# Audio token embedding, hash-bucketed attention and routed LoRA experts

A Trainium2 kernel in raw Bass, and a series of changes to it. Each change is traced through the code, then its result is given.

The kernel first walks 16 groups of 512 tokens: the tensor engine projects them, the vector and gpsimd engines normalise them, the scalar engine applies Gelu, and the query parts, value rows and bucket codes go to DRAM. It then runs attention over 16 pairs of heads with 128 steps per pair: the tensor engine forms scores in PSUM, the vector engine scales 1536 columns by `coeff`, the scalar engine exponentiates, and gpsimd adds the near and far parts of the last 512 columns. The results accumulate in `acc`, are copied, transposed, divided by their denominators in `attended` and added into `hidden`. A last pass over the groups routes and applies the experts. Ordering between engines, and much of the ordering within one, comes from hand-counted semaphores, several of which start above zero because memsets increment them.

## The inputs

The reference program's inputs, by name, type and shape:

~~~text
x: float32 [2, 327680]
L0_tok_W: float32 [256, 80]
L0_tok_b: float32 [256]
L0_tok_ln_gamma: float32 [256]
L0_tok_ln_beta: float32 [256]
L0_attn_Wq: float32 [256, 256]
L0_attn_bq: float32 [256]
L0_attn_Wv: float32 [256, 256]
L0_attn_bv: float32 [256]
L0_attn_hyperplanes: float32 [17, 6]
L0_ffn_base_w: float32 [256, 256]
L0_ffn_base_b: float32 [256]
L0_ffn_lora_A: float32 [8, 256, 16]
L0_ffn_lora_B: float32 [8, 16, 256]
L0_ffn_router_w: float32 [8, 256]
L0_ffn_router_b: float32 [8]
~~~

## The kernel

This version passes the check below. Parts that the changes do not touch are left out, as marked.

~~~python
import concourse.bass as bass
from concourse import mybir
from contextlib import ExitStack
FP32, BF16, FP16, INT32 = mybir.dt.float32, mybir.dt.bfloat16, mybir.dt.float16, mybir.dt.int32
ALU = mybir.AluOpType
ACT = mybir.ActivationFunctionType
AX = mybir.AxisListType
BATCH, SEQ, FRAME, HID = 2, 4096, 80, 256
HEADS, DH, BITS = 16, 16, 6
BUCKETS = 1 << BITS
EXPERTS, RANK = 8, 16
TOKENS = BATCH * SEQ
P = 128
GROUP = 512
SUB = GROUP // P
GROUPS = TOKENS // GROUP
FB = HID // P
TT = SEQ // P
HALF = 2048
CHUNK = 1024
MULT = 1536
EXPD = HALF - MULT
BANK = 512
ALL_HEADS = BATCH * HEADS
STEPS = 2 * (SEQ // HALF) * TT
HEAD_STEPS = STEPS // 2
LN_EPS = 1e-5
LORA_SCALE = 2.0
QS = 4.0
SCORE = 1.0 / (QS * QS * HID ** 0.5)
FAR, NEAR = float(BUCKETS - 2), float(BUCKETS - 1)
SAFE = 1700.0
KEEP_5_BITS = -(1 << 19)
BIG = 30720.0
C_SLOTS, P_SLOTS, N_SLOTS = 3, 4, 2
class Steps:
    def __init__(self, eng, sem, base):
        self.eng, self.sem, self.base, self.n = eng, sem, base, 0
    def mark(self, ins):
        ins.then_inc(self.sem, 1)
        self.n += 1
        return self.n
    def wait(self, n):
        self.eng.wait_ge(self.sem, self.base + n)
def audio_tower(nc, x_t, w_tok, gamma, beta, wq_t, bq, wv_t, bv, hyper, hyper_b, base_w_t, base_b, lora_a, lora_b,
                router_t, router_b, eye, powers, head_ones, bucket_of, expert_rows, out, force_general=False):
    q_parts = nc.dram_tensor("q_parts", (2, HID, TOKENS), FP16).ap()
    v_rows = nc.dram_tensor("v_rows", (TOKENS, HID), FP32).ap()
    code_rows = nc.dram_tensor("code_rows", (HEADS, TOKENS), BF16).ap()
    norm_rows = nc.dram_tensor("norm_rows", (HEADS, TOKENS), FP32).ap()
    nu_rows = nc.dram_tensor("nu_rows", (HEADS, BATCH, SEQ), FP16).ap()
    with ExitStack() as ctx:
        def sb(name, shape, dt):
            return ctx.enter_context(nc.sbuf_tensor(name, shape, dt))
        def sem(name):
            return ctx.enter_context(nc.semaphore(name))
# ... lines 57 to 97 left out
        def scratch(at, n, shape=None):
            v = flat[:, at:at + n]
            return v.rearrange("p (a b) -> p a b", b=shape) if shape else v
        def narrow(at, n, rows, dt):
            return coeff[0:rows, :, :].rearrange("p a b -> p (a b)")[:, at:at + n].bitcast(dt)
# ... lines 103 to 140 left out
        psum = ctx.enter_context(nc.psum_tensor("psum", [P, 8 * BANK], FP32))
        def banks(a, n, shape=None, rows=P):
            v = psum[0:rows, a * BANK:(a + n) * BANK]
            return v.rearrange("p (a b) -> p a b", b=shape) if shape else v
# ... lines 145 to 206 left out
        masked_ready = sem("masked_ready")
        scaled = sem("scaled")
        masked_exp = sem("masked_exp")
        mixed = sem("mixed")
        probs_ready = sem("probs_ready")
        probs_used = sem("probs_used")
        acc_copied = sem("acc_copied")
        acc_turned = sem("acc_turned")
        acc_free = sem("acc_free")
        att_steps = sem("att_steps")
        key_hots = sem("key_hots")
        f_x2 = sem("f_x2")
# ... lines 219 to 232 left out
        WEIGHT_LOADS = 18
        HEAD_LOADS = 15
        PIECE = 512
        PIECES = SEQ // PIECE + 4
        block = ctx.enter_context(nc.Block())
        def lag(eng, s, value):
            if not (isinstance(value, int) and value <= 0):
                eng.wait_ge(s, value)
        def over_groups(eng, body):
            body(0)
            with eng.Fori(1, GROUPS) as g:
                body(g)
        @block.sync
        def _(sp):
            n = 0
            for dst, src in (
                (wtok_sb[:, :], w_tok),
                (gamma_sb[:, :], gamma.rearrange("(a n) -> a n", a=1).broadcast_to((P, HID))),
                (beta_sb[:, :], beta.rearrange("(a n) -> a n", a=1).broadcast_to((P, HID))),
                (wq_sb[:, :, :], wq_t.rearrange("(c p) n -> p c n", p=P)),
                (wv_sb[:, :, :], wv_t.rearrange("(c p) n -> p c n", p=P)),
                (base_sb[:, :, :], base_w_t.rearrange("(c p) n -> p c n", p=P)),
# ... lines 255 to 267 left out
                sp.dma_start(dst, src).then_inc(weights_in, 16)
                n += 1
            assert n == WEIGHT_LOADS
            sp.wait_ge(consts_set, 1)
            for h in range(HEADS):
                f, r = divmod(h * DH, P)
                sp.dma_start(plane_sb[r:r + DH, f, h * BITS:(h + 1) * BITS], hyper[0:DH, :]).then_inc(planes_in, 16)
                sp.dma_start(plane_b[h * BITS:(h + 1) * BITS, :], hyper_b).then_inc(planes_in, 16)
            sp.wait_ge(consts_set, 3)
            def group(g):
                lag(sp, tok_ready, g)
                sp.dma_start(x_in[0:FRAME, :], x_t[:, bass.ds(g * GROUP, GROUP)]).then_inc(x_loaded, 16)
                def leave(g):
                    sp.wait_ge(v_ready, g + 1)
                    sp.wait_ge(q16_ready, g + 1)
                    sp.wait_ge(norm_ready, g + 1)
                    sp.dma_start(v_rows[bass.ds(g * GROUP, GROUP), :].rearrange("(k p) c -> p k c", p=P), v_sb).then_inc(v_stored, 16)
                    for part in range(2):
                        sp.dma_start(q_parts[part, :, bass.ds(g * GROUP, GROUP)].rearrange("(f p) s -> p f s", p=P), q16[part]).then_inc(q_stored, 16)
                    sp.dma_start(norm_rows[:, bass.ds(g * GROUP, GROUP)], norm_sb[:, :]).then_inc(norm_stored, 16)
                    sp.wait_ge(codes_ready, g + 1)
                    sp.dma_start(code_rows[:, bass.ds(g * GROUP, GROUP)], code_sb[:, :]).then_inc(code_stored, 16)
                leave(g)
            over_groups(sp, group)
            sp.wait_ge(norm_stored, 16 * GROUPS)
            sp.wait_ge(v_stored, 16 * GROUPS)
            sp.wait_ge(q_stored, 32 * GROUPS)
            sp.wait_ge(code_stored, 16 * GROUPS)
            for b in range(BATCH):
                sp.dma_start(norms[b * HEADS:(b + 1) * HEADS, :], norm_rows[:, b * SEQ:(b + 1) * SEQ]).then_inc(norms_in, 16)
            def operand_rows(k_dst, q_dst, h16, off, s):
                for i in range(4):
                    for dst, part in ((k_dst, i // 2), (q_dst, i % 2)):
                        sp.dma_start(dst[DH * i:DH * (i + 1), :],
                                     q_parts[part, bass.ds(h16, DH), bass.ds(off, SEQ)]).then_inc(s, 16)
            sp.wait_ge(flag_ready, 1)
            wide = sp.value_load(flag[0:1, 0:1], min_val=0, max_val=1)
            with sp.If(wide < 1):
                sp.wait_ge(nu_ready, 1)
                for b in range(BATCH):
                    sp.dma_start(nu_rows[:, b, :], nu16[b * HEADS:(b + 1) * HEADS, :]).then_inc(nu_stored, 16)
                sp.wait_ge(nu_stored, 16 * BATCH)
            with sp.Else():
                with sp.Fori(0, BATCH) as b:
                    with sp.Fori(0, HEADS) as local:
                        h = b * HEADS + local
                        sp.wait_ge(gen_nu, h + 1)
                        operand_rows(k_op[0], q_op[0], local * DH, b * SEQ, gen_in)
                        sp.wait_ge(gen_nu, h + 2)
                        sp.dma_start(nu_rows[bass.ds(local, 1), bass.ds(b, 1), :].rearrange("a b (i p) -> (a b i) p", p=P), nu_t16[:, :]).then_inc(nu_stored, 16)
                sp.wait_ge(nu_stored, 16 * ALL_HEADS)
            def load_head(b, local, odd, first=False):
                h = b * HEADS + local
                s = head_in[odd]
                if not first:
                    sp.wait_ge(probs_used, (h - 1) * HEAD_STEPS + P_SLOTS)
                operand_rows(k_op[odd], q_op[odd], local * DH, b * SEQ, s)
                for i in range(4):
                    sp.dma_start(q_near[odd][DH * i:DH * (i + 1), :, :],
                                 q_parts[i % 2, bass.ds(local * DH, DH), bass.ds(b * SEQ, SEQ)].rearrange("d (a s) -> d a s", a=2)[:, :, MULT:HALF]).then_inc(s, 16)
                sp.dma_start(codes[odd][:, :], code_rows[bass.ds(local, 1), bass.ds(b * SEQ, SEQ)].broadcast_to((P, SEQ))).then_inc(s, 16)
                sp.dma_start(v_op[odd][:, :, 0:DH],
                             v_rows[bass.ds(b * SEQ, SEQ), bass.ds(local * DH, DH)].rearrange("(i p) d -> p i d", p=P)).then_inc(s, 16)
                lag(sp, shift_rows, h * PIECES)
                sp.dma_start(nu_b[P // 2:P, :], nu_rows[bass.ds(local, 1), bass.ds(b, 1), :].rearrange("a b s -> (a b) s").broadcast_to((P // 2, SEQ))).then_inc(s, 16)
            load_head(0, 0, 0, first=True)
            load_head(0, 1, 1, first=True)
            with sp.Fori(1, HEADS // 2) as pair:
                for odd in range(2):
                    load_head(0, pair * 2 + odd, odd)
            with sp.Fori(0, HEADS // 2) as pair:
                for odd in range(2):
                    load_head(1, pair * 2 + odd, odd)
            def out_group(g):
                sp.wait_ge(f_out, g + 1)
                sp.dma_start(out[bass.ds(g * GROUP, GROUP), :].rearrange("(k p) c -> p k c", p=P), out_sb).then_inc(stored, 16)
            with sp.Fori(0, GROUPS) as g:
                out_group(g)
            sp.wait_ge(stored, 16 * GROUPS)
        @block.gpsimd
        def _(pool):
            pool.memset(plane_sb[:, :, :], 0.0).then_inc(consts_set, 1)
            pool.memset(neg_half[:, :], -0.5).then_inc(consts_set, 1)
            pool.memset(x_in[:, :], 1.0).then_inc(consts_set, 1)
            pool.memset(ones_row, 1.0).then_inc(consts_set, 1)
            pool.wait_ge(consts_set, 4)
            pool.wait_ge(weights_in, 16 * WEIGHT_LOADS)
            def inv_sqrt(n):
                pool.wait_ge(var_ready, n)
                pool.tensor_tensor(rstd[:, :], var_e[:, :], neg_half[:, :], ALU.pow).then_inc(rstd_ready, 1)
            def group(g):
                inv_sqrt(g * 2 + 1)
                pool.wait_ge(y_ready, g + 1)
                pool.tensor_tensor(y, y, gamma_sb[:, :].unsqueeze(1).broadcast_to((P, SUB, HID)), ALU.mult).then_inc(gained, 1)
                pool.wait_ge(gained, g + 1)
                pool.tensor_tensor(y, y, beta_sb[:, :].unsqueeze(1).broadcast_to((P, SUB, HID)), ALU.add).then_inc(affine_ready, 1)
                inv_sqrt(g * 2 + 2)
            over_groups(pool, group)
            up = slice(P // 2, P)
            def piece(h, odd, i):
                if i < SEQ // PIECE:
                    to = q_op[odd][up, i * PIECE:(i + 1) * PIECE]
                    pool.tensor_tensor(to, to, nu_b[up, i * PIECE:(i + 1) * PIECE], ALU.mult).then_inc(shift_rows, 1)
                else:
                    c, far = divmod(i - SEQ // PIECE, 2)
                    std = q_op[odd][up, c * HALF + MULT:(c + 1) * HALF]
                    if far:
                        pool.tensor_tensor(std, std, far_add[up, c, :], ALU.add).then_inc(shift_rows, 1)
                    else:
                        pool.tensor_tensor(q_near[odd][up, c, :], q_near[odd][up, c, :], std, ALU.add).then_inc(shift_rows, 1)
                pool.wait_ge(shift_rows, h * PIECES + (i + 1))
            pool.wait_ge(onehots, 1)
            for i in range(PIECES):
                piece(0, 0, i)
            with pool.Fori(0, BATCH) as b:
                with pool.Fori(0, HEADS // 2) as p:
                    pair = b * (HEADS // 2) + p
                    for n in range(STEPS):
                        pool.wait_ge(masked_exp, pair * (2 * STEPS) + (2 * n + 4))
                        to = work[:, n % P_SLOTS, MULT:HALF]
                        pool.tensor_tensor(to, to, near_p[:, n % N_SLOTS, :], ALU.add).then_inc(mixed, 1)
                        if 20 <= n < 20 + PIECES:
                            pool.wait_ge(mixed, pair * STEPS + (n + N_SLOTS + 1))
                            if n == 20:
                                pool.wait_ge(onehots, pair * 2 + 2)
                            piece(pair * 2 + 1, 1, n - 20)
                        if HEAD_STEPS + 20 <= n < HEAD_STEPS + 20 + PIECES:
                            with pool.If(pair < ALL_HEADS // 2 - 1):
                                pool.wait_ge(mixed, pair * STEPS + (n + N_SLOTS + 1))
                                if n == HEAD_STEPS + 20:
                                    pool.wait_ge(onehots, pair * 2 + 3)
                                piece(pair * 2 + 2, 0, n - HEAD_STEPS - 20)
            with pool.Fori(0, GROUPS) as g:
                inv_sqrt(g + 2 * GROUPS + 1)
        @block.scalar
        def _(act):
            act.wait_ge(weights_in, 16 * WEIGHT_LOADS)
            def group(g):
                act.wait_ge(affine_ready, g + 1)
                act.activation(hidden[:, bass.ds(g * SUB, SUB), :], y, ACT.Gelu).then_inc(gelu_ready, 1)
                act.wait_ge(x1t_psum, g + 1)
                act.activation(x1t, xtp, ACT.Copy).then_inc(x1t_ready, 1)
                act.wait_ge(q_psum, g + 1)
                for f in range(FB):
                    act.activation(q32[:, f, :], qp[:, f, :], ACT.Identity, bias=bq_sb[:, f:f + 1]).then_inc(q32_ready, 1)
                act.wait_ge(q32_ready, g * FB + FB)
                act.activation(sq, q32, ACT.Square, scale=QS).then_inc(sq_ready, 1)
                act.wait_ge(v_psum, g + 1)
                lag(act, v_stored, g * 16)
                act.activation(v_sb, vp, ACT.Copy).then_inc(v_ready, 1)
            over_groups(act, group)
            act.wait_ge(peak_ready, 1)
            act.activation(mids, norms, ACT.Sqrt, scale=peak[:, 0:1]).then_inc(mids_ready, 1)
            def copy_acc(rounds, half):
                act.wait_ge(probs_used, rounds * TT + P_SLOTS + TT)
                act.wait_ge(acc_turned, rounds + 1)
                act.activation(att_sb[:, half, :], acc[half], ACT.Copy).then_inc(acc_copied, 1)
            with act.Fori(0, ALL_HEADS // 2) as pair:
                for n in range(STEPS):
                    act.wait_ge(probs_used, pair * STEPS + (n + 1))
                    act.wait_ge(mixed, pair * STEPS + (n + 1))
                    act.wait_ge(masked_ready, pair * STEPS + (n + 1))
                    act.activation(work[:, n % P_SLOTS, MULT:HALF], x_far, ACT.Exp, scale=FAR * SCORE).then_inc(masked_exp, 1)
                    act.activation(near_p[:, n % N_SLOTS, :], x_near, ACT.Exp, scale=NEAR * SCORE).then_inc(masked_exp, 1)
                    act.wait_ge(scaled, pair * (2 * STEPS) + (2 * n + 5))
                    act.activation(work[:, n % P_SLOTS, 0:MULT], work[:, n % P_SLOTS, 0:MULT], ACT.Exp, scale=SCORE).then_inc(probs_ready, 1)
                    if n % TT == 3 and n > TT:
                        copy_acc(pair * 4 + (n // TT - 1), (n // TT - 1) % 2)
                copy_acc(pair * 4 + 3, 1)
            with act.Fori(0, GROUPS) as g:
                act.wait_ge(f_x2t_psum, g + 1)
                act.activation(x2t, x2tp, ACT.Copy).then_inc(f_x2t, 1)
                act.wait_ge(f_diff, g + 1)
                act.activation(e_w[:, :, :], e_w[:, :, :], ACT.Exp).then_inc(f_exp, 1)
                act.wait_ge(f_wt_psum, g + 1)
                act.activation(w_t[:, :], w_tp, ACT.Copy).then_inc(f_wt, 1)
                act.wait_ge(f_wexp_psum, g + 1)
                act.activation(w_exp, w_exp_p, ACT.Copy).then_inc(f_wexp, 1)
        @block.tensor
        def _(pe):
            pe.wait_ge(weights_in, 16 * WEIGHT_LOADS)
            pe.wait_ge(consts_set, 4)
            pe.wait_ge(planes_in, 32 * HEADS)
            def group(g):
                pe.wait_ge(x_loaded, g * 16 + 16)
                lag(pe, norm_ready, g)
                for k in range(SUB):
                    mm = pe.matmul(hp[:, k, :], x_in[:, k * P:(k + 1) * P], wtok_sb[:, :], start=True, stop=True)
                mm.then_inc(tok_ready, 1)
                pe.wait_ge(x1_ready, g + 1)
                lag(pe, codes_ready, g)
                for k in range(SUB):
                    for f in range(FB):
                        mm = pe.transpose(xtp[:, f, k * P:(k + 1) * P], x1[:, k, f * P:(f + 1) * P], eye_sb[:, :])
                mm.then_inc(x1t_psum, 1)
                pe.wait_ge(x1t_ready, g + 1)
                lag(pe, q32_ready, g * FB)
                for f in range(FB):
                    for c in range(FB):
                        mm = pe.matmul(qp[:, f, :], wq_sb[:, c, f * P:(f + 1) * P], x1t[:, c, :], start=(c == 0), stop=(c == FB - 1))
                mm.then_inc(q_psum, 1)
                lag(pe, v_ready, g)
                for k in range(SUB):
                    for c in range(FB):
                        pe.matmul(vp[:, k, :], x1t[:, c, k * P:(k + 1) * P], wv_sb[:, c, :], start=(c == 0), stop=False)
                    mm = pe.matmul(vp[:, k, :], ones_row, bv_row, start=False, stop=True)
                mm.then_inc(v_psum, 1)
                pe.wait_ge(q32_ready, g * FB + FB)
                pe.wait_ge(y_ready, g + 1)
                for f in range(FB):
                    mm = pe.matmul(planes_p, plane_sb[:, f, :], q32[:, f, :], start=(f == 0), stop=(f == FB - 1))
                mm.then_inc(planes_psum, 1)
                pe.wait_ge(sq_ready, g + 1)
                for f in range(FB):
                    mm = pe.matmul(norm_p, ones_h[:, f, :], sq[:, f, :], start=(f == 0), stop=(f == FB - 1))
                mm.then_inc(norm_psum, 1)
                pe.wait_ge(bits_ready, g + 1)
                pe.matmul(code_row_p, powers_sb[:, :], bits[:, :], start=True, stop=True)
                for k in range(SUB):
                    mm = pe.matmul(code_col_p[:, k * HEADS:(k + 1) * HEADS], bits[:, k * P:(k + 1) * P], powers_sb[:, :], start=True, stop=True)
                mm.then_inc(codes_psum, 1)
            over_groups(pe, group)
            pe.wait_ge(flag_ready, 1)
            wide = pe.value_load(flag[0:1, 0:1], min_val=0, max_val=1)
            with pe.If(wide > 0):
                pe.wait_ge(gen_zero, 2)
                with pe.Fori(0, ALL_HEADS) as h:
                    with pe.Fori(0, TT) as i:
                        pe.wait_ge(gen_in, h * (8 * 16) + 8 * 16)
                        for c in range(4):
                            n = (h * TT + i) * 4 + c
                            pe.wait_ge(gen_maxed, n + 1)
                            for j in range(2):
                                mm = pe.matmul(x_slot[c % 2][:, j * BANK:(j + 1) * BANK], q_op[0][:, bass.ds(i * P, P)],
                                               k_op[0][:, c * CHUNK + j * BANK:c * CHUNK + (j + 1) * BANK], start=True, stop=True)
                            mm.then_inc(gen_scores, 1)
                    pe.wait_ge(gen_rows, h * TT + TT)
                    pe.transpose(psum[0:TT, 4 * BANK:4 * BANK + P], row_max[:, :], eye_sb[:, :]).then_inc(gen_turned, 1)
            def scores(pair, n):
                odd, half, t = n // HEAD_STEPS, n // TT % 2, n % TT
                keys = k_op[odd][:, t * P:(t + 1) * P]
                pe.wait_ge(scaled, pair * (2 * STEPS) + (2 * n + 2))
                for j in range(2):
                    q0 = half * HALF + j * BANK
                    mm = pe.matmul(x_pair[:, j * BANK:(j + 1) * BANK], keys, q_op[odd][:, q0:q0 + BANK], start=True, stop=True)
                mm.then_inc(pair_ready, 1)
                q0 = half * HALF + CHUNK
                pe.matmul(x_single[n % 2], keys, q_op[odd][:, q0:q0 + BANK], start=True, stop=True).then_inc(single_ready, 1)
            def masked_scores(pair, n):
                odd, half, t = n // HEAD_STEPS, n // TT % 2, n % TT
                keys = k_op[odd][:, t * P:(t + 1) * P]
                pe.wait_ge(masked_exp, pair * (2 * STEPS) + (2 * n + 2))
                pe.matmul(x_far, keys, q_op[odd][:, half * HALF + MULT:(half + 1) * HALF], start=True, stop=True)
                pe.matmul(x_near, keys, q_near[odd][:, half, :], start=True, stop=True).then_inc(masked_ready, 1)
            def values(pair, n):
                odd, half, t = n // HEAD_STEPS, n // TT % 2, n % TT
                if t == 0:
                    pe.wait_ge(acc_free, pair * 4 + (n // TT + 1))
                pe.wait_ge(probs_ready, pair * STEPS + (n + 1))
                pe.wait_ge(mixed, pair * STEPS + (n + N_SLOTS + 1))
                for j in range(4):
                    mm = pe.matmul(acc[half][32 * j:32 * (j + 1), :], v_op[odd][:, t, :], work[:, n % P_SLOTS, j * BANK:(j + 1) * BANK],
                                   start=(t == 0), stop=(t == TT - 1), tile_position=(0, 32 * j))
                mm.then_inc(probs_used, 1)
            def turn(rounds, half):
                pe.wait_ge(acc_copied, rounds + 1)
                for i in range(4):
                    mm = pe.transpose(acc[half][:, i * P:(i + 1) * P], att_sb[:, half, i * P:(i + 1) * P], eye_sb[:, :])
                mm.then_inc(acc_turned, 1)
            pe.wait_ge(shift_rows, PIECES)
            for n in range(2):
                scores(0, n)
                masked_scores(0, n)
            with pe.Fori(0, ALL_HEADS // 2) as pair:
                for n in range(STEPS):
                    if n + 2 == HEAD_STEPS:
                        pe.wait_ge(shift_rows, pair * (2 * PIECES) + 2 * PIECES)
                    if n + 2 < STEPS:
                        scores(pair, n + 2)
                        values(pair, n)
                        masked_scores(pair, n + 2)
                    else:
                        if n + 2 == STEPS:
                            with pe.If(pair < ALL_HEADS // 2 - 1):
                                pe.wait_ge(shift_rows, pair * (2 * PIECES) + 3 * PIECES)
                                scores(pair + 1, 0)
                        values(pair, n)
                        with pe.If(pair < ALL_HEADS // 2 - 1):
                            if n + 1 == STEPS:
                                scores(pair + 1, 1)
                            masked_scores(pair + 1, n + 2 - STEPS)
                    if n % TT == 4 and n > TT:
                        turn(pair * 4 + (n // TT - 1), (n // TT - 1) % 2)
                turn(pair * 4 + 3, 1)
            with pe.Fori(0, GROUPS) as g:
                pe.wait_ge(f_x2, g + 1)
                for k in range(SUB):
                    for f in range(FB):
                        mm = pe.transpose(x2tp[:, f, k * P:(k + 1) * P], x2[:, k, f * P:(f + 1) * P], eye_sb[:, :])
                mm.then_inc(f_x2t_psum, 1)
                pe.wait_ge(f_x2t, g + 1)
                for k in range(SUB):
                    for c in range(FB):
                        pe.matmul(logit_p[:, k * EXPERTS:(k + 1) * EXPERTS], x2t[:, c, k * P:(k + 1) * P], router_sb[:, c, :], start=(c == 0), stop=False)
# ... lines 572 to 589 left out
        def _(dve):
            PRO, EPI = 28, 23
            def apart(s):
                s.mark(dve.memset(wait_carrier[:, :], 0.0))
            def norm_stats(s, src, eps):
                apart(s)
                for k in range(SUB):
                    at = s.mark(dve.bn_stats(stats[:, k, :], src(k)))
                s.wait(at)
                apart(s)
                for k in range(SUB):
                    at = s.mark(dve.bn_aggr(mv[:, k, :], stats[:, k, :]))
                s.wait(at)
                dve.tensor_scalar(var_e[:, :], mv[:, :, 1], eps, None, ALU.add).then_inc(var_ready, 1)
            def normalise(s, dst, src, done):
                for k in range(SUB):
                    ins = dve.tensor_scalar(dst(k), src(k), mv[:, k, 0:1], rstd[:, k:k + 1], ALU.subtract, ALU.mult)
                    if k < SUB - 1:
                        s.mark(ins)
                ins.then_inc(done, 1)
# ... lines 610 to 618 left out
            VEC0 = 5
            def group(g):
                s = Steps(dve, vec, g * PRO + VEC0)
                dve.wait_ge(tok_ready, g + 1)
                norm_stats(s, lambda k: hp[:, k, :], LN_EPS)
                dve.wait_ge(rstd_ready, g * 2 + 1)
                normalise(s, lambda k: y[:, k, :], lambda k: hp[:, k, :], y_ready)
                dve.wait_ge(gelu_ready, g + 1)
                norm_stats(s, lambda k: hidden[:, bass.ds(g * SUB + k, 1), :].rearrange("p a c -> p (a c)"), LN_EPS)
                dve.wait_ge(rstd_ready, g * 2 + 2)
                normalise(s, lambda k: x1[:, k, :], lambda k: hidden[:, bass.ds(g * SUB + k, 1), :].rearrange("p a c -> p (a c)"), x1_ready)
                dve.wait_ge(q32_ready, g * FB + FB)
                lag(dve, q_stored, g * 32)
                s.wait(s.mark(dve.tensor_scalar(q16[0], q32, QS, None, ALU.mult)))
                dve.scalar_tensor_tensor(q16[1], q32, QS, q16[0], ALU.mult, ALU.subtract).then_inc(q16_ready, 1)
                dve.wait_ge(planes_psum, g + 1)
                dve.tensor_scalar(bits[:, :], planes_p, plane_b[:, 0:1], 0.0, ALU.add, ALU.is_ge).then_inc(bits_ready, 1)
                dve.wait_ge(norm_psum, g + 1)
                lag(dve, norm_stored, g * 16)
                dve.tensor_copy(norm_sb[:, :], norm_p).then_inc(norm_ready, 1)
                dve.wait_ge(codes_psum, g + 1)
                lag(dve, code_stored, g * 16)
                s.mark(dve.tensor_copy(code_sb[:, :], code_row_p))
                dve.tensor_copy(code_cols[:, bass.ds(g * SUB, SUB), :], code_col_p.rearrange("p (k h) -> p k h", h=HEADS)).then_inc(codes_ready, 1)
                assert s.n == PRO
            over_groups(dve, group)
# ... lines 645 to 650 left out
            s.wait(s.mark(dve.tensor_reduce(peak_all[:, :], peak_t[0:1, :], AX.X, ALU.max)))
            s.wait(s.mark(dve.tensor_scalar(peak_all[:, :], peak_all[:, :], -1.0 if force_general else SAFE, None, ALU.is_le)))
            dve.tensor_scalar(flag[:, :], peak_all[:, :], -1.0, 1.0, ALU.mult, ALU.add).then_inc(flag_ready, 1)
            dve.wait_ge(mids_ready, 1)
# ... lines 655 to 660 left out
            wide = dve.value_load(flag[0:1, 0:1], min_val=0, max_val=1)
            with dve.If(wide > 0):
                dve.memset(x_slot[0], 0.0).then_inc(gen_maxed, 1)
                dve.memset(x_slot[1], 0.0).then_inc(gen_maxed, 1)
                dve.memset(q_op[0][P // 2:P, :], 0.0).then_inc(gen_zero, 1)
                dve.memset(k_op[0][P // 2:P, :], 0.0).then_inc(gen_zero, 1)
                dve.memset(nu_t16[:, :], 0.0).then_inc(gen_nu, 1)
                with dve.Fori(0, ALL_HEADS) as h:
                    with dve.Fori(0, TT) as i:
                        for c in range(4):
                            n = (h * TT + i) * 4 + c
                            dve.wait_ge(gen_scores, n + 1)
                            dve.tensor_reduce(row_max4[:, c:c + 1], x_slot[c % 2], AX.X, ALU.max).then_inc(gen_maxed, 1)
                        dve.wait_ge(gen_maxed, (h * TT + i) * 4 + 6)
                        dve.tensor_reduce(row_max[:, bass.ds(i, 1)], row_max4[:, :], AX.X, ALU.max).then_inc(gen_rows, 1)
                        dve.wait_ge(gen_rows, h * TT + i + 1)
                    dve.wait_ge(gen_turned, h + 1)
# ... lines 678 to 681 left out
                    dve.wait_ge(nu_stored, h * 16 + 16)
            with dve.Else():
                dve.wait_ge(nu_stored, 16 * BATCH)
            for bank in (x_pair, *x_single):
                dve.memset(bank, 0.0).then_inc(scaled, 1)
            for bank in (x_far, x_near):
                dve.memset(bank, 0.0).then_inc(masked_exp, 1)
            dve.memset(inv_den[:, :], 0.0).then_inc(att_steps, 1)
            dve.memset(att_tok[:, :, :], 0.0).then_inc(att_steps, 1)
            for i in range(N_SLOTS):
                dve.memset(near_p[:, i, :], 0.0).then_inc(mixed, 1)
            for i in range(P_SLOTS):
                dve.memset(work[:, i, :], 0.0).then_inc(probs_used, 1)
            for i in range(2):
                dve.memset(acc[i], 0.0).then_inc(acc_free, 1)
                dve.memset(att_sb[:, i, :], 0.0).then_inc(acc_turned, 1)
            def onehot(nth, odd, b, local):
                dve.wait_ge(head_in[odd], nth * (16 * HEAD_LOADS) + 16 * HEAD_LOADS)
                up = slice(P // 2, P)
                dve.tensor_scalar(k_op[odd][up, :], codes[odd][up, :], bucket_col[up, 0:1], None, ALU.is_equal).then_inc(key_hots, 1)
                last = codes[odd][up, :].rearrange("p (a s) -> p a s", a=2)[:, :, MULT:HALF]
                dve.tensor_scalar(q_near[odd][up, :, :], last, bucket_col[up, 0:1], -BIG, ALU.not_equal, ALU.mult).then_inc(key_hots, 1)
                dve.tensor_scalar(far_add[up, :, :], last, bucket_col[up, 0:1], -BIG, ALU.is_equal, ALU.mult).then_inc(key_hots, 1)
                dve.tensor_scalar(q_op[odd][up, :], codes[odd][up, :], bucket_col[up, 0:1], NEAR, ALU.is_equal, ALU.subtract).then_inc(onehots, 1)
                dve.tensor_copy(code_col[odd][:, :], code_cols[:, bass.ds(b * TT, TT), bass.ds(local, 1)].rearrange("p i a -> p (i a)")).then_inc(code_col_ready, 1)
            def coefficient(pair, n):
                odd, half, t = n // HEAD_STEPS, n // TT % 2, n % TT
                if t == 0 and half == 0:
                    dve.wait_ge(code_col_ready, pair * 2 + (odd + 1))
                dve.tensor_scalar(coeff[:, n % C_SLOTS, :], codes[odd][:, half * HALF:half * HALF + MULT], code_col[odd][:, t:t + 1],
                                  FAR, ALU.is_equal, ALU.add).then_inc(coeff_ready, 1)
            def attended(rounds, half, b, local):
                turned = acc[half].rearrange("p (i j d) -> p j i d", j=4, d=32)
                inv = inv_den[:, :].rearrange("p (j i) -> p j i", j=4)
                dve.wait_ge(acc_turned, rounds + 3)
                dve.reciprocal(inv, turned[:, :, :, DH]).then_inc(att_steps, 1)
                dve.wait_ge(att_steps, rounds * 2 + 3)
                dve.tensor_tensor(att_tok[:, :, :].rearrange("p (j i) d -> p j i d", j=4), turned[:, :, :, 0:DH],
                                  inv.unsqueeze(3).broadcast_to((P, 4, 4, DH)), ALU.mult).then_inc(acc_free, 1)
                dve.wait_ge(acc_free, rounds + 3)
                rows = hidden[:, bass.ds(b * TT + half * 16, 16), bass.ds(local * DH, DH)]
                dve.tensor_tensor(rows, rows, att_tok[:, :, :], ALU.add).then_inc(att_steps, 1)
            onehot(0, 0, 0, 0)
            def scale(pair, n, tile, q0, width):
                dve.tensor_tensor(work[:, n % P_SLOTS, q0:q0 + width], tile, coeff[:, n % C_SLOTS, q0:q0 + width], ALU.mult).then_inc(scaled, 1)
            def head_pair(pair, b, p):
                dve.wait_ge(scaled, pair * (2 * STEPS) + 3)
                coefficient(pair, 0)
                for n in range(STEPS):
                    if n + 1 < STEPS:
                        if n >= 2:
                            dve.wait_ge(scaled, pair * (2 * STEPS) + (2 * n + 1))
                        coefficient(pair, n + 1)
                    dve.wait_ge(probs_used, pair * STEPS + (n + 1))
                    dve.wait_ge(coeff_ready, pair * STEPS + (n + 1))
                    dve.wait_ge(pair_ready, pair * STEPS + (n + 1))
                    scale(pair, n, x_pair, 0, CHUNK)
                    dve.wait_ge(single_ready, pair * STEPS + (n + 1))
                    scale(pair, n, x_single[n % 2], CHUNK, BANK)
                    if n == 6:
                        with dve.If(p > 0):
                            attended(pair * 4 - 1, 1, b, (p * 2 + HEADS - 1) & (HEADS - 1))
                        with dve.Else():
                            with dve.If(b > 0):
                                attended(pair * 4 - 1, 1, 0, HEADS - 1)
                    if n == 12:
                        onehot(pair, 1, b, p * 2 + 1)
                    if n == HEAD_STEPS + 12:
                        with dve.If(p < HEADS // 2 - 1):
                            onehot(pair + 1, 0, b, (p * 2 + 2) & (HEADS - 1))
                        with dve.Else():
                            with dve.If(b < 1):
                                onehot(pair + 1, 0, 1, 0)
                    if n % TT == 6 and n > TT:
                        r = n // TT - 1
                        attended(pair * 4 + r, r % 2, b, p * 2 + r // 2)
            with dve.Fori(0, BATCH) as b:
                with dve.Fori(0, HEADS // 2) as p:
                    head_pair(b * (HEADS // 2) + p, b, p)
            attended(2 * ALL_HEADS - 1, 1, 1, HEADS - 1)
            def after(g):
                s = Steps(dve, vec, g * EPI + VEC2)
                rows = lambda k: hidden[:, bass.ds(g * SUB + k, 1), :].rearrange("p a c -> p (a c)")
                norm_stats(s, rows, LN_EPS)
                dve.wait_ge(rstd_ready, g + 2 * GROUPS + 1)
                normalise(s, lambda k: x2[:, k, :], rows, f_x2)
                dve.wait_ge(f_logits, g + 1)
# ... lines 769 to 784 left out
                lag(dve, stored, g * 16)
                dve.tensor_tensor(out_sb, out_p, hidden[:, bass.ds(g * SUB, SUB), :], ALU.add).then_inc(f_out, 1)
                assert s.n == EPI
            over_groups(dve, after)
def kernel(**inputs):
    import numpy as _np
    import concourse.bacc as _bacc
    from concourse import mybir as _mybir
    from concourse.bass_utils import run_bass_kernel_spmd as _run
    x = inputs["x"]
# ... lines 795 to 825 left out
    args = [nc.dram_tensor(k, v.shape, _mybir.dt.from_np(v.dtype), kind="ExternalInput").ap() for k, v in arrays.items()]
    out = nc.dram_tensor("out", (TOKENS, HID), FP32, kind="ExternalOutput").ap()
# ... lines 828 to 831 left out
~~~

## The check

Each version is built for the chip and then run in the instruction-level simulator with its race detector on. The run must end, and the outputs must be finite and agree with the reference within bounds. A version can fail by a data race (a PSUM bank conflict among them), a semaphore race, a deadlock, NaN or inf, wrong values, a read of memory that it has not written, or a refusal by the build. The simulator fills memory that was never written with NaN and refuses most reads of bytes that still belong to an earlier tile.

## Change 1, to the kernel above

This one passes the check and is taken as given; a later change starts from it.

~~~diff
--- before.py
+++ after.py
@@ -364,6 +364,11 @@
                 inv_sqrt(g * 2 + 2)
             over_groups(pool, group)
             up = slice(P // 2, P)
+            def first_piece(b, local, odd):
+                h = b * HEADS + local
+                pool.wait_ge(onehots, h + 1)
+                pool.tensor_copy(code_col[odd][:, :], code_cols[:, bass.ds(b * TT, TT), bass.ds(local, 1)].rearrange("p i a -> p (i a)")).then_inc(code_col_ready, 1)
+                pool.wait_ge(code_col_ready, h + 1)
             def piece(h, odd, i):
                 if i < SEQ // PIECE:
                     to = q_op[odd][up, i * PIECE:(i + 1) * PIECE]
~~~

## Change 2, on top of change 1

~~~diff
--- before.py
+++ after.py
@@ -381,7 +381,7 @@
                     else:
                         pool.tensor_tensor(q_near[odd][up, c, :], q_near[odd][up, c, :], std, ALU.add).then_inc(shift_rows, 1)
                 pool.wait_ge(shift_rows, h * PIECES + (i + 1))
-            pool.wait_ge(onehots, 1)
+            first_piece(0, 0, 0)
             for i in range(PIECES):
                 piece(0, 0, i)
             with pool.Fori(0, BATCH) as b:
@@ -391,16 +391,23 @@
                         pool.wait_ge(masked_exp, pair * (2 * STEPS) + (2 * n + 4))
                         to = work[:, n % P_SLOTS, MULT:HALF]
                         pool.tensor_tensor(to, to, near_p[:, n % N_SLOTS, :], ALU.add).then_inc(mixed, 1)
+                        if n == 18:
+                            pool.wait_ge(mixed, pair * STEPS + (n + N_SLOTS + 1))
+                            first_piece(b, p * 2 + 1, 1)
                         if 20 <= n < 20 + PIECES:
                             pool.wait_ge(mixed, pair * STEPS + (n + N_SLOTS + 1))
-                            if n == 20:
-                                pool.wait_ge(onehots, pair * 2 + 2)
                             piece(pair * 2 + 1, 1, n - 20)
+                        if n == HEAD_STEPS + 18:
+                            with pool.If(p < HEADS // 2 - 1):
+                                pool.wait_ge(mixed, pair * STEPS + (n + N_SLOTS + 1))
+                                first_piece(b, (p * 2 + 2) & (HEADS - 1), 0)
+                            with pool.Else():
+                                with pool.If(b < 1):
+                                    pool.wait_ge(mixed, pair * STEPS + (n + N_SLOTS + 1))
+                                    first_piece(1, 0, 0)
                         if HEAD_STEPS + 20 <= n < HEAD_STEPS + 20 + PIECES:
                             with pool.If(pair < ALL_HEADS // 2 - 1):
                                 pool.wait_ge(mixed, pair * STEPS + (n + N_SLOTS + 1))
-                                if n == HEAD_STEPS + 20:
-                                    pool.wait_ge(onehots, pair * 2 + 3)
                                 piece(pair * 2 + 2, 0, n - HEAD_STEPS - 20)
             with pool.Fori(0, GROUPS) as g:
                 inv_sqrt(g + 2 * GROUPS + 1)
@@ -700,7 +707,7 @@
             for i in range(2):
                 dve.memset(acc[i], 0.0).then_inc(acc_free, 1)
                 dve.memset(att_sb[:, i, :], 0.0).then_inc(acc_turned, 1)
-            def onehot(nth, odd, b, local):
+            def onehot(nth, odd):
                 dve.wait_ge(head_in[odd], nth * (16 * HEAD_LOADS) + 16 * HEAD_LOADS)
                 up = slice(P // 2, P)
                 dve.tensor_scalar(k_op[odd][up, :], codes[odd][up, :], bucket_col[up, 0:1], None, ALU.is_equal).then_inc(key_hots, 1)
@@ -708,7 +715,6 @@
                 dve.tensor_scalar(q_near[odd][up, :, :], last, bucket_col[up, 0:1], -BIG, ALU.not_equal, ALU.mult).then_inc(key_hots, 1)
                 dve.tensor_scalar(far_add[up, :, :], last, bucket_col[up, 0:1], -BIG, ALU.is_equal, ALU.mult).then_inc(key_hots, 1)
                 dve.tensor_scalar(q_op[odd][up, :], codes[odd][up, :], bucket_col[up, 0:1], NEAR, ALU.is_equal, ALU.subtract).then_inc(onehots, 1)
-                dve.tensor_copy(code_col[odd][:, :], code_cols[:, bass.ds(b * TT, TT), bass.ds(local, 1)].rearrange("p i a -> p (i a)")).then_inc(code_col_ready, 1)
             def coefficient(pair, n):
                 odd, half, t = n // HEAD_STEPS, n // TT % 2, n % TT
                 if t == 0 and half == 0:
@@ -726,7 +732,7 @@
                 dve.wait_ge(acc_free, rounds + 3)
                 rows = hidden[:, bass.ds(b * TT + half * 16, 16), bass.ds(local * DH, DH)]
                 dve.tensor_tensor(rows, rows, att_tok[:, :, :], ALU.add).then_inc(att_steps, 1)
-            onehot(0, 0, 0, 0)
+            onehot(0, 0)
             def scale(pair, n, tile, q0, width):
                 dve.tensor_tensor(work[:, n % P_SLOTS, q0:q0 + width], tile, coeff[:, n % C_SLOTS, q0:q0 + width], ALU.mult).then_inc(scaled, 1)
             def head_pair(pair, b, p):
@@ -734,8 +740,6 @@
                 coefficient(pair, 0)
                 for n in range(STEPS):
                     if n + 1 < STEPS:
-                        if n >= 2:
-                            dve.wait_ge(scaled, pair * (2 * STEPS) + (2 * n + 1))
                         coefficient(pair, n + 1)
                     dve.wait_ge(probs_used, pair * STEPS + (n + 1))
                     dve.wait_ge(coeff_ready, pair * STEPS + (n + 1))
@@ -750,13 +754,10 @@
                             with dve.If(b > 0):
                                 attended(pair * 4 - 1, 1, 0, HEADS - 1)
                     if n == 12:
-                        onehot(pair, 1, b, p * 2 + 1)
+                        onehot(pair, 1)
                     if n == HEAD_STEPS + 12:
-                        with dve.If(p < HEADS // 2 - 1):
-                            onehot(pair + 1, 0, b, (p * 2 + 2) & (HEADS - 1))
-                        with dve.Else():
-                            with dve.If(b < 1):
-                                onehot(pair + 1, 0, 1, 0)
+                        with dve.If(pair < ALL_HEADS // 2 - 1):
+                            onehot(pair + 1, 0)
                     if n % TT == 6 and n > TT:
                         r = n // TT - 1
                         attended(pair * 4 + r, r % 2, b, p * 2 + r // 2)
~~~

The change moves the code_col copy from onehot on the vector engine into first_piece on gpsimd, and removes the wait on scaled ahead of coefficient(pair, n + 1). Two things are to be checked: whether each coeff slot has been read by its last scale before coefficient overwrites it, and whether first_piece writes code_col[odd] after the previous head's last read and before the next head's first.

`coeff` has `C_SLOTS` = 3, so at `n` = 2 `coefficient(pair, 3)` writes slot 0, which both `scale` calls of step 0 read. In pair 0, `scaled` stands at 3 from the memsets of `x_pair` and `x_single`; step 0's first `scale` makes it 4, its second 5. By then the vector engine has waited for step 1's `pair_ready` and `single_ready`, which come from `scores(pair, 1)` after `scaled` reached 2 * 1 + 2 = 4. `coeff_ready` at 2 shows only an instruction issued before those scales, and four memsets satisfy `probs_used` at 2. Count 5 is shown by nothing, so the read of columns 1024 to 1535 of slot 0 is unordered against the overwrite.

`first_piece` waits for `onehots` at `h + 1`. Each `onehot` is queued behind the last `coefficient` that reads that `code_col[odd]`, and the next head's first one waits for `code_col_ready`. This place holds.

Three vector instructions separate read and write in the queue, but no semaphore count shows the read complete, and the check reports a race on `coeff`.

Verdict: it fails with a data race.

Result: the version failed with a data race.

~~~text
RaceCondition: Single-core race (core 0)
WRITE(coeff) without proper synchronization with prior op READ(coeff) which is DVE instruction #615, but this WRITE is only synchronized with DVE instructions through #614.
Prior Instruction I-5830 : DVE TensorTensor wait:S[single_ready]>=R[DVE_tmp_5823] out=[dt.float32@work_set+1024:[[8192, 128], [1, 512]]] in=[dt.float32@psum_set+1024:[[4096, 128], [1, 512]], dt.bfloat16@coeff_set+1024:[[4608, 128], [1, 512]]] op=AluOpType.mult  update:S[scaled]++1
[cut]
~~~

## Change 3, to the kernel above

~~~diff
--- before.py
+++ after.py
@@ -715,7 +715,7 @@
                 inv = inv_den[:, :].rearrange("p (j i) -> p j i", j=4)
                 dve.wait_ge(acc_turned, rounds + 3)
                 dve.reciprocal(inv, turned[:, :, :, DH]).then_inc(att_steps, 1)
-                dve.wait_ge(att_steps, rounds * 2 + 3)
+                dve.wait_ge(att_steps, rounds * 2 + 1)
                 dve.tensor_tensor(att_tok[:, :, :].rearrange("p (j i) d -> p j i d", j=4), turned[:, :, :, 0:DH],
                                   inv.unsqueeze(3).broadcast_to((P, 4, 4, DH)), ALU.mult).then_inc(acc_free, 1)
                 dve.wait_ge(acc_free, rounds + 3)
~~~

The change lowers the att_steps count that attended waits for between its reciprocal and its multiply from rounds * 2 + 3 to rounds * 2 + 1. Two things are to be checked: whether the reciprocal's write of inv_den is complete before the multiply reads it, and whether the previous round's add into hidden has finished reading att_tok before the multiply overwrites it.

The memsets of `inv_den` and `att_tok` bring `att_steps` to 2, and each call of `attended` adds two, one with its reciprocal and one with its final add. Before round r the count is 2r + 2, and the reciprocal of round r makes it 2r + 3. The new wait asks for `rounds * 2 + 1`, which is 1 in round 0, already met by the first memset. The multiply that follows reads `inv_den` at once, and the `acc_turned` wait stands before the reciprocal. The Trainium skill's VectorE page says that program order does not make a same-engine read-after-write safe, so the multiply can read old denominators.

The previous round's add makes the count 2r + 2, which the new wait does not show either. It lies at least 25 steps back, however, and the step's `pair_ready` wait depends on `scores`, which waited for a `scaled` increment from a later instruction of the same FIFO vector queue. That read of `att_tok` is finished. The race is on `inv_den`, from round 0 on.

Verdict: it fails with a data race.

Result: the version failed with a data race.

~~~text
RaceCondition: Single-core race (core 0)
READ(inv_den) without proper synchronization with prior op WRITE(inv_den) which is DVE instruction #736, but this READ is only synchronized with DVE instructions through #731.
Prior Instruction I-6294 : DVE Reciprocal wait:S[acc_turned]>=R[DVE_tmp_6291] out=[dt.float32@inv_den_set:[[16, 128], [1, 16]]] in=[dt.float32@psum_set+3088:[[4096, 128], [32, 4], [128, 4]]]  update:S[att_steps]++1
Current Instruction I-6300 : DVE TensorTensor wait:S[att_steps]>=R[DVE_tmp_6297] out=[dt.float32@att_tok_set:[[256, 128], [1, 256]]] in=[dt.float32@psum_set+3072:[[4096, 128], [32, 4], [128, 4], [1, 16]], dt.float32@inv_den_set:[[16, 128], [1, 16], [0, 16]]] op=AluOpType.mult  update:S[acc_free]++1
~~~

## Change 4, to the kernel above

~~~diff
--- before.py
+++ after.py
@@ -394,8 +394,6 @@
                         if HEAD_STEPS + 20 <= n < HEAD_STEPS + 20 + PIECES:
                             with pool.If(pair < ALL_HEADS // 2 - 1):
                                 pool.wait_ge(mixed, pair * STEPS + (n + N_SLOTS + 1))
-                                if n == HEAD_STEPS + 20:
-                                    pool.wait_ge(onehots, pair * 2 + 3)
                                 piece(pair * 2 + 2, 0, n - HEAD_STEPS - 20)
             with pool.Fori(0, GROUPS) as g:
                 inv_sqrt(g + 2 * GROUPS + 1)
~~~

The change removes gpsimd's wait on onehots before the first piece call for the next pair's even head. Two things are to be checked: whether the writes of q_op[0], q_near[0] and far_add by onehot(pair + 1, 0) are ordered before the piece calls that use them, and whether that head's rows of nu_b have landed before piece multiplies by them.

At `n` = 84, which is `HEAD_STEPS + 20`, gpsimd has already waited for `masked_exp` at `pair * (2 * STEPS) + 172`. Two memsets plus two increments per step make that the scalar engine's step 84. Before issuing it, the scalar engine passed its step 83 wait for `scaled` at `pair * (2 * STEPS) + 171`, which is three memsets plus both scales of every step up to step 83 of this pair. The vector engine issues `onehot(pair + 1, 0, ...)` at `n` = 76, ahead of the scales of step 83, and the Trainium skill's PSUM page calls its queue strict FIFO. The writes of `k_op[0]`, `q_near[0]`, `far_add` and `q_op[0]` are therefore complete. Both sides skip only pair 15.

`load_head` issues 8 operand loads, 4 of `q_near`, and one each of `codes`, `v_op` and `nu_b`: 15, equal to `HEAD_LOADS`. `onehot` starts by waiting for `nth * (16 * HEAD_LOADS) + 16 * HEAD_LOADS` on `head_in[odd]`, all sixteenths of all fifteen loads. The same chain through `scaled` and `masked_exp` thus carries the landing of `nu_b` to gpsimd before its first multiply.

Verdict: it passes the check.

Result: the version passed the check.

## Change 5, to the kernel above

~~~diff
--- before.py
+++ after.py
@@ -242,6 +242,20 @@
             body(0)
             with eng.Fori(1, GROUPS) as g:
                 body(g)
+        def two_stages(eng, ahead, both, behind):
+            ahead(0)
+            both(0)
+            with eng.Fori(1, GROUPS - 1) as g:
+                both(g)
+            behind(GROUPS - 1)
+        def after_groups(eng, body):
+            body(0, 0, 2)
+            body(1, 1, 2)
+            with eng.Fori(1, GROUPS // 2 - 1) as two:
+                body(two * 2, 0, 2)
+                body(two * 2 + 1, 1, 2)
+            body(GROUPS - 2, 0, 1)
+            body(GROUPS - 1, 1, 0)
         @block.sync
         def _(sp):
             n = 0
@@ -274,21 +288,26 @@
                 sp.dma_start(plane_sb[r:r + DH, f, h * BITS:(h + 1) * BITS], hyper[0:DH, :]).then_inc(planes_in, 16)
                 sp.dma_start(plane_b[h * BITS:(h + 1) * BITS, :], hyper_b).then_inc(planes_in, 16)
             sp.wait_ge(consts_set, 3)
-            def group(g):
+            def load_group(g):
                 lag(sp, tok_ready, g)
                 sp.dma_start(x_in[0:FRAME, :], x_t[:, bass.ds(g * GROUP, GROUP)]).then_inc(x_loaded, 16)
-                def leave(g):
-                    sp.wait_ge(v_ready, g + 1)
-                    sp.wait_ge(q16_ready, g + 1)
-                    sp.wait_ge(norm_ready, g + 1)
-                    sp.dma_start(v_rows[bass.ds(g * GROUP, GROUP), :].rearrange("(k p) c -> p k c", p=P), v_sb).then_inc(v_stored, 16)
-                    for part in range(2):
-                        sp.dma_start(q_parts[part, :, bass.ds(g * GROUP, GROUP)].rearrange("(f p) s -> p f s", p=P), q16[part]).then_inc(q_stored, 16)
-                    sp.dma_start(norm_rows[:, bass.ds(g * GROUP, GROUP)], norm_sb[:, :]).then_inc(norm_stored, 16)
-                    sp.wait_ge(codes_ready, g + 1)
-                    sp.dma_start(code_rows[:, bass.ds(g * GROUP, GROUP)], code_sb[:, :]).then_inc(code_stored, 16)
+            def leave(g):
+                sp.wait_ge(v_ready, g + 1)
+                sp.wait_ge(q16_ready, g + 1)
+                sp.wait_ge(norm_ready, g + 1)
+                sp.wait_ge(codes_ready, g + 1)
+                sp.dma_start(v_rows[bass.ds(g * GROUP, GROUP), :].rearrange("(k p) c -> p k c", p=P), v_sb).then_inc(v_stored, 16)
+                for part in range(2):
+                    sp.dma_start(q_parts[part, :, bass.ds(g * GROUP, GROUP)].rearrange("(f p) s -> p f s", p=P), q16[part]).then_inc(q_stored, 16)
+                sp.dma_start(norm_rows[:, bass.ds(g * GROUP, GROUP)], norm_sb[:, :]).then_inc(norm_stored, 16)
+                sp.dma_start(code_rows[:, bass.ds(g * GROUP, GROUP)], code_sb[:, :]).then_inc(code_stored, 16)
+            load_group(0)
+            load_group(1)
+            with sp.Fori(0, GROUPS - 2) as g:
+                load_group(g + 2)
                 leave(g)
-            over_groups(sp, group)
+            leave(GROUPS - 2)
+            leave(GROUPS - 1)
             sp.wait_ge(norm_stored, 16 * GROUPS)
             sp.wait_ge(v_stored, 16 * GROUPS)
             sp.wait_ge(q_stored, 32 * GROUPS)
~~~

The change adds the helpers two_stages and after_groups, and splits the sync engine's group into load_group and leave, with loads issued two groups ahead and the codes_ready wait moved before all stores. Two things are to be checked: whether tok_ready can reach load_group(g + 2)'s count before leave(g) has issued its stores, and whether x_in is overwritten only after the matmuls of the preceding group have read it.

`load_group(g + 2)` waits for `tok_ready` at g + 2, so the token matmuls of group g + 1 must finish first. They need `x_loaded` at 16 * (g + 2), from a load already issued, and `norm_ready` at g + 1. Finishing group g's work asks for `q_stored` at `g * 32` and for `v_stored`, `norm_stored` and `code_stored` at `g * 16`: stores of groups before g, issued by earlier calls of `leave`. The same counts let `codes_ready` reach g + 1 before any store of group g, so its earlier place blocks nothing. Loads 0 and 1 plus 14 trips make 16 loads; 14 trips plus two calls make 16 calls of `leave`.

`x_in` is one buffer. `mm.then_inc(tok_ready, 1)` sits on the fourth matmul of a group, and matmuls complete in program order, as the Trainium skill's TensorE page states. The load of group g + 2 is thus issued after all four reads of group g + 1. Those reads had waited for the full `x_loaded` count, so only one load is in flight on that semaphore. The two added helpers have no caller in the printed code.

Verdict: it passes the check.

Result: the version passed the check.
